# A change to a kernel

A Trainium2 kernel in Tile for eight cores. Each change is traced through the code before it is run; then its result is given, and at the end why.

## The inputs

From the reference program:

~~~python
kernel_name = 'mk_seq_postln_d2_jaxref_r8_b075c5'
~~~

The reference program's inputs, by name, type and shape, before any split over the cores:

~~~text
L0_attn_x: bfloat16 [4, 256, 256]
L0_attn_w_project: bfloat16 [768, 256]
L0_attn_w_out: bfloat16 [256, 256]
L0_ffn_gate_w: bfloat16 [704, 256]
L0_ffn_up_w: bfloat16 [704, 256]
L0_ffn_down_w: bfloat16 [256, 704]
L0_ffn_gate_s: bfloat16 [704]
L0_ffn_up_s: bfloat16 [704]
L0_ffn_down_s: bfloat16 [256]
L1_attn_Wq: bfloat16 [256, 256]
L1_attn_bq: bfloat16 [256]
L1_attn_Wk: bfloat16 [256, 256]
L1_attn_bk: bfloat16 [256]
L1_attn_Wv: bfloat16 [256, 256]
L1_attn_bv: bfloat16 [256]
L1_attn_Wo: bfloat16 [256, 256]
L1_attn_bo: bfloat16 [256]
L1_ffn_W_up: bfloat16 [1024, 256]
L1_ffn_W_gate: bfloat16 [1024, 256]
L1_ffn_W_down: bfloat16 [256, 1024]
~~~

## The kernel

This version passes the check below.

~~~python
import numpy as np
import ml_dtypes
from concourse import bass, mybir
from concourse.masks import make_identity
from concourse.replica_groups import get_cc_xor_peer_info
BF = mybir.dt.bfloat16
F32 = mybir.dt.float32
ALU = mybir.AluOpType
ACTF = mybir.ActivationFunctionType
AX = mybir.AxisListType
NEG = -1.0e9
ALL8 = ("core_a", "core_b", "hbm")
def input_shard_spec():
    return {
        "L0_attn_x": (("core_a", "core_b"), None, None),
        "L0_attn_w_out": (ALL8, None),
        "L0_ffn_gate_w": (ALL8, None),
        "L0_ffn_up_w": (ALL8, None),
        "L0_ffn_down_w": (ALL8, None),
        "L0_ffn_gate_s": (ALL8,),
        "L0_ffn_up_s": (ALL8,),
        "L0_ffn_down_s": (ALL8,),
        "L1_attn_Wq": (ALL8, None),
        "L1_attn_Wk": (ALL8, None),
        "L1_attn_Wv": (ALL8, None),
        "L1_attn_Wo": (ALL8, None),
        "L1_ffn_W_up": (ALL8, None),
        "L1_ffn_W_gate": (ALL8, None),
        "L1_ffn_W_down": (ALL8, None),
    }
GROUPS = ((1, 3), (3, 6), (6, 7), (7, 8))
def group(r):
    return [lo <= r < hi for lo, hi in GROUPS].index(True)
def send_to_rank0(cc, arm, slots, mine, sems):
    core, r = arm.logical % 128, arm.logical % 8
    def to_rank0(i):
        return get_cc_xor_peer_info(core - r + i, i, node_id_4=arm.node_id_4)
    if r:
        peer = to_rank0(r)
        cc.remote_dma(slots[:, r, :], mine[:], remote_sem=sems[group(r)], pid=peer.peer_pid,
                      routing_id=peer.peer_routing_id, dma_engine_mask=peer.peer_dma_mask)
    else:
        for i, (lo, hi) in enumerate(GROUPS):
            cc.wait_inc(sems[i], sum(to_rank0(j).peer_dma_mask.bit_count() for j in range(lo, hi)),
                        acquire=[slots[:, lo:hi, :]])
def kernel(tc, ins, outs):
    nc = tc.nc
    out = outs[0]
    q_i = np.arange(128)
    cst_np = np.zeros((128, 386 + 512), np.float32)
    cst_np[:, 0:128] = np.eye(128)
    cst_np[:, 128:256] = np.where(q_i[None, :] > q_i[:, None], NEG, 0.0)
    cst_np[:, 256:384] = cst_np[:, 128:256].T
    cst_np[17::32, 384] = 1.0
    cst_np[16::32, 385] = -1.0
    for g in range(4):
        cst_np[g, 386 + 128 * g:386 + 128 * (g + 1)] = 1.0
    tbl_np = np.zeros((2, 128, 2), np.float32)
    tbl_np[:, 16::32, 0] = -1.0
    tbl_np[0, 17::32, 0] = NEG
    cst_d = nc.inline_tensor(cst_np.astype(ml_dtypes.bfloat16), name="c_const")
    tbl_d = nc.inline_tensor(tbl_np.astype(ml_dtypes.bfloat16), name="c_masks")
    ET = mybir.EngineType
    import contextlib
    with contextlib.ExitStack() as es:
        sb = es.enter_context(tc.sbuf_pool(name="sb", bufs=1))
        psp = es.enter_context(tc.psum_pool(name="psp", bufs=1))
        A = [psp.tile([128, 512], F32, name=f"psA{j}") for j in range(4)]
        B = [psp.tile([128, 512], F32, name=f"psB{j}") for j in range(4)]
        def bfv(t, j):
            return t[j][:].bitcast(BF)
        r1 = sb.tile([128, 8, 256], BF, name="r1")
        rg = sb.tile([128, 4, 8, 88], BF, name="rg")
        r2 = sb.tile([128, 8, 128], BF, name="r2")
        rqk = sb.tile([128, 4, 8, 64], BF, name="rqk")
        r3 = sb.tile([128, 8, 768], BF, name="r3")
        rs = sb.tile([128, 8, 3], F32, name="rs")
        xr = sb.tile([128, 2, 128], BF, name="xr")
        yall = sb.tile([128, 8, 256], BF, name="yall")
        cc = es.enter_context(tc.collective(
            replica_groups=[list(range(8))],
            shared_outs=[r1[:], rg[:], r2[:], rqk[:], r3[:], rs[:], xr[:], yall[:]], sems=11))
        s1, s2, s3, ss, sx, sy, sz, sw, sv, sg_, sq_ = cc.sems
        es.enter_context(tc.manual_schedule())
        ident = sb.tile([128, 128], BF, name="ident")
        make_identity(nc, ident[:])
        warm = sb.tile([128, 512], BF, name="warm")
        wqp = sb.tile([128, 2, 2, 16, 32], BF, name="wqp")
        v_aug = sb.tile([128, 2, 16, 17], BF, name="v_aug")
        pkq = sb.tile([128, 4, 64], BF, name="pkq")
        ones = sb.tile([128, 128], F32, name="ones")
        ones_row = sb.tile([128, 128], BF, name="ones_row")
        mhalf = sb.tile([128, 1], F32, name="mhalf")
        eps = sb.tile([128, 1], F32, name="eps")
        junk = sb.tile([128, 256], BF, name="junk")
        bpad = sb.tile([128, 2, 128], BF, name="bpad")
        rows = sb.tile([128, 256], BF, name="rows")
        bv_col = sb.tile([128, 2], BF, name="bv_col")
        bv_bc = sb.tile([128, 2, 128], BF, name="bv_bc")
        gs = sb.tile([88, 2], BF, name="gs")
        dsc = sb.tile([32, 1], BF, name="dsc")
        nc.vector.memset(warm[:], 0.0)
        nc.vector.memset(mhalf[:], -0.5)
        nc.vector.memset(eps[:], 1e-5)
        nc.vector.memset(wqp[:], 0.0)
        maxpad = [sb.tile([128, 2, 128], BF, name=f"maxpad{i}") for i in range(4)]
        nc.vector.memset(v_aug[:], 1.0)
        nc.vector.memset(pkq[:], 0.0)
        nc.vector.memset(rows[:], 0.0)
        nc.vector.memset(bpad[:], 0.0)
        for t in maxpad:
            nc.vector.memset(t[:], 0.0)
        nc.gpsimd.dma_start(out=gs[:, 0:1], in_=ins["L0_ffn_gate_s"].rearrange("(p o) -> p o", o=1))
        nc.gpsimd.dma_start(out=gs[:, 1:2], in_=ins["L0_ffn_up_s"].rearrange("(p o) -> p o", o=1))
        nc.gpsimd.dma_start(out=dsc[:], in_=ins["L0_ffn_down_s"].rearrange("(p o) -> p o", o=1))
        for i, n in enumerate(["L1_attn_bq", "L1_attn_bk"]):
            nc.gpsimd.dma_start(out=bpad[0:4, i].rearrange("g (j i) -> g j i", i=32)[:, :, 0:16],
                                in_=ins[n].rearrange("(g j i) -> g j i", j=4, i=16))
        nc.gpsimd.dma_start(out=rows[0:1, :], in_=ins["L1_attn_bo"].rearrange("(o f) -> o f", o=1))
        nc.gpsimd.dma_start(out=bv_col[:], in_=ins["L1_attn_bv"].rearrange("(k p) -> p k", p=128))
        nc.gpsimd.memset(ones[:], 1.0)
        nc.gpsimd.memset(ones_row[:], 1.0)
        def warm_pe(n, t, j, w=512):
            for _ in range(n):
                nc.tensor.matmul(t[j][:, 0:w], warm[:, 0:128], warm[:, 0:w], start=True, stop=True)
        pe_pid = nc.tensor.partition_id()
        h_own, h_oth = nc.tensor.snap(pe_pid & 1), nc.tensor.snap(1 - (pe_pid & 1))
        xv = ins["L0_attn_x"].rearrange("o (h p) f -> (o h) p f", h=2)
        x_all = sb.tile([128, 2, 256], BF, name="x_all")
        cst = sb.tile([128, 386], BF, name="cst")
        sel = sb.tile([128, 512], BF, name="sel")
        tbl = sb.tile([128, 2], BF, name="tbl")
        wp = sb.tile([128, 6, 256], BF, name="wp")
        gw = sb.tile([88, 2, 256], BF, name="gw")
        dw = sb.tile([32, 704], BF, name="dw")
        wsm = sb.tile([32, 5, 256], BF, name="wsm")
        w1 = sb.tile([128, 3, 256], BF, name="w1")
        wpd = ins["L0_attn_w_project"].rearrange("(b p) f -> p b f", p=128)
        nc.sync.dma_start(out=x_all[:], in_=xv.rearrange("h p f -> p h f"))
        nc.scalar.dma_start(out=wp[:, 2:4, :], in_=wpd[:, 2:4, :])
        pid = nc.sync.partition_id()
        hh = nc.sync.snap(pid & 1)
        nc.scalar.dma_start(out=wp[:, 0:2, :], in_=wpd[:, 0:2, :])
        nc.scalar.dma_start(out=cst[:], in_=cst_d[:, 0:386])
        nc.sync.dma_start(out=tbl[:], in_=tbl_d[bass.ds(hh, 1), :, :].rearrange("o p f -> (o p) f"))
        nc.scalar.dma_start(out=wp[:, 4:6, :], in_=wpd[:, 4:6, :])
        nc.scalar.preload_act_table_set("natural_log_exp_and_others")
        nc.sync.dma_start(out=dw[:], in_=ins["L0_ffn_down_w"][:, :])
        nc.sync.dma_start(out=wsm[:, 0, :], in_=ins["L0_attn_w_out"][:, :])
        nc.sync.dma_start(out=w1[:, 0, :], in_=ins["L1_ffn_W_up"][:, :])
        nc.sync.dma_start(out=w1[:, 1, :], in_=ins["L1_ffn_W_gate"][:, :])
        nc.sync.dma_start(out=w1[:, 2, :], in_=ins["L1_ffn_W_down"].rearrange("d (a f) -> (d a) f", a=4))
        nc.sync.dma_start(out=gw[:, 0, :], in_=ins["L0_ffn_gate_w"][:, :])
        nc.sync.dma_start(out=gw[:, 1, :], in_=ins["L0_ffn_up_w"][:, :])
        for i, n in enumerate(["L1_attn_Wq", "L1_attn_Wk", "L1_attn_Wv", "L1_attn_Wo"]):
            nc.sync.dma_start(out=wsm[:, 1 + i, :], in_=ins[n][:, :])
        nc.sync.dma_start(out=sel[:], in_=cst_d[:, 386:898])
        qcol, kcol, kcol_oth = cst[:, 384:385], cst[:, 385:386], tbl[:, 0:1]
        wvT = sb.tile([128, 2, 256], BF, name="wvT")
        pk1 = sb.tile([128, 256], BF, name="pk1")
        pkg = sb.tile([128, 4, 88], BF, name="pkg")
        pk2 = sb.tile([128, 128], BF, name="pk2")
        pk3 = sb.tile([128, 768], BF, name="pk3")
        xT = sb.tile([128, 2, 256], BF, name="xT")
        vcopy, scopy = nc.vector.tensor_copy, nc.scalar.copy
        warm_pe(3, B, 3)
        def t_wp(wi, pt):
            for k in range(2):
                for b in range(2):
                    o0 = (k * 2 + b) * 128
                    nc.tensor.transpose(pt[:, o0:o0 + 128], wp[:, 2 * wi + b, k * 128:(k + 1) * 128], ident[:])
        def wqp_evac(wi, pt):
            vcopy(wqp[:, wi, :, :, 0:16].rearrange("p k h i -> p (k h) i"),
                  pt[:, 0:512].rearrange("p (c i) -> p c i", i=16))
        pt = [bfv(A, 1), bfv(A, 3)]
        x_tok = [x_all[:, bass.ds(h, 1), :].rearrange("p o f -> p (o f)") for h in (h_own, h_oth)]
        for k in range(2):
            for h in range(2):
                nc.tensor.transpose(pt[k][:, h * 128:(h + 1) * 128],
                                    x_tok[h][:, k * 128:(k + 1) * 128], ident[:])
        scopy(xT[:, 0, :], pt[0][:, 0:256])
        vcopy(xT[:, 1, :], pt[1][:, 0:256])
        t_wp(1, bfv(A, 0))
        wqp_evac(1, bfv(A, 0))
        t_wp(0, bfv(A, 2))
        wqp_evac(0, bfv(A, 2))
        def l0_w(wi):
            return lambda k, g: wqp[:, wi, k, 4 * g:4 * g + 4, :].rearrange("p h i -> p (h i)")
        def proj(o, w, gs2, xx, n, biased=False):
            for i, g in enumerate(gs2):
                for k in range(2):
                    nc.tensor.matmul(o[:, i * n:(i + 1) * n], w(k, g), xx(k), start=(k == 0 and not biased),
                                     stop=(k == 1), skip_group_check=biased)
        def bias_qk(t, w, lo, hi, c0=0):
            nc.tensor.matmul(t[:, c0:c0 + hi - lo], bpad[:, w, :], sel[:, lo:hi], start=True, stop=True)
        def vproj(o, xx, wv, biased=False):
            for k in range(2):
                nc.tensor.matmul(o, xx(k), wv(k), start=(k == 0 and not biased), stop=(k == 1),
                                 skip_group_check=biased)
        class Attn:
            QB = (7, 7, 0, 0)
            def __init__(self, L, bank):
                self.bank = bank
                self.qT = [sb.tile([128, 2, 128], BF, name=f"qT{L}{h}") for h in range(2)]
                self.kT = [sb.tile([128, 2, 256], BF, name=f"kT{L}{h}") for h in range(2)]
                self.q2 = [sb.tile([128, 2, 128], BF, name=f"q2{L}{i}") for i in range(4)]
                self.pT = [sb.tile([128, 2, 2, 128], BF, name=f"pT{L}{i}") for i in range(8)]
                self.att = [sb.tile([128, 128], BF, name=f"att{L}{h}") for h in range(2)]
                self.attT = [sb.tile([128, 128], BF, name=f"attT{L}{h}") for h in range(2)]
                self.rc = [sb.tile([128, 8], F32, name=f"rc{L}{h}") for h in range(2)]
            def ev_q(self, hf, pp, act):
                src = pp.rearrange("p (g q) -> p g q", g=2)
                if act:
                    nc.scalar.activation(self.qT[hf][:], src, ACTF.Identity, bias=qcol)
                else:
                    nc.vector.tensor_scalar(self.qT[hf][:], src, qcol, None, ALU.add)
            def ev_k(self, hf, b, src, act):
                dst, col = self.kT[hf][:, :, b * 128:(b + 1) * 128], kcol_oth if b else kcol
                if act:
                    nc.scalar.activation(dst, src, ACTF.Identity, bias=col)
                else:
                    nc.vector.tensor_scalar(dst, src, col, None, ALU.add)
            def mask(self, i, st):
                m = cst[:, 128 * (1 + st):128 * (2 + st)]
                nc.tensor.matmul(self.bank[i][:].rearrange("p (g k) -> p g k", g=2)[:, :, 0:128], ident[:],
                                 m[:, None, :].broadcast_to((128, 2, 128)), start=True, stop=True)
            def S1(self, i, g2):
                hf, j = divmod(i, 4)
                pr = slice(32 * j, 32 * j + 32)
                nc.tensor.matmul(self.bank[i][:, g2 * 256:(g2 + 1) * 256], self.qT[hf][pr, g2, :],
                                 self.kT[hf][pr, g2, :], start=False, stop=True, skip_group_check=True)
            def S(self, ii):
                for g2 in range(2):
                    for i in ii:
                        self.S1(i, g2)
            def ST1(self, i, g2, b):
                hf, j = divmod(i, 4)
                pr = slice(32 * j, 32 * j + 32)
                c0 = (g2 * 2 + b) * 128
                nc.tensor.matmul(self.bank[i][:, c0:c0 + 128], self.kT[hf][pr, g2, b * 128:(b + 1) * 128],
                                 self.q2[self.stage(i)][pr, g2, :], start=False, stop=True, skip_group_check=True)
            def S_ST(self, i, ii):
                for g2 in range(2):
                    self.S1(i, g2)
                    for b in range(2):
                        self.ST1(ii, g2, b)
            def rmax(self, i):
                c0 = 32 * (i % 4) + 16
                nc.vector.tensor_reduce(maxpad[self.stage(i)][:, :, c0:c0 + 1],
                                        self.bank[i][:].rearrange("p (g k) -> p g k", g=2), AX.X, ALU.max)
            def stage(self, i):
                return i // 2
            def qmm(self, s):
                nc.tensor.matmul(self.bank[self.QB[s]][:, 0:256], ident[:], self.qT[s // 2][:].rearrange("p g q -> p (g q)"),
                                 start=True, stop=True)
            def maxmm(self, s):
                t = self.bank[self.QB[s]]
                for g2 in range(2):
                    nc.tensor.matmul(t[:, g2 * 128:(g2 + 1) * 128], maxpad[s][:, g2, :], ident[:],
                                     start=False, stop=True, skip_group_check=True)
            def ev_q2(self, s, copy):
                pr = slice(64 * (s % 2), 64 * (s % 2) + 64)
                copy(self.q2[s][pr].rearrange("p g q -> p (g q)"), self.bank[self.QB[s]][pr, 0:256])
            def ST(self, ii):
                for g2 in range(2):
                    for b in range(2):
                        for i in ii:
                            self.ST1(i, g2, b)
            def exp(self, i):
                nc.scalar.activation(self.pT[i][:].rearrange("p g b q -> p (g b q)"), self.bank[i][:],
                                     ACTF.Exp, scale=0.25)
            def pv(self, pp, i):
                ov = pp[:, 0:256].rearrange("p (h i) -> p h i", i=32)
                hf, j = divmod(i, 4)
                for g2 in range(2):
                    hl = g2 * 4 + j
                    for b in range(2):
                        nc.tensor.matmul(ov[:, hl, 0:17], self.pT[i][:, g2, b, :],
                                         v_aug[:, b, 8 * hf + hl, :], start=(b == 0), stop=(b == 1))
            def core(self, v, pack, pack2, pack3, resid, wo, borow):
                bank = self.bank
                rmax, mask, ST, exp = self.rmax, lambda i: self.mask(i, 1), self.ST, self.exp
                rmax(0)
                mask(0)
                self.mask(4, 0)
                self.mask(5, 0)
                self.qmm(0)
                rmax(1)
                self.maxmm(0)
                mask(1)
                self.mask(6, 0)
                self.ev_q2(0, scopy)
                self.S((4, 5, 6))
                rmax(2)
                ST((0, 1))
                exp(0)
                rmax(3)
                self.maxmm(1)
                self.ev_q2(1, scopy)
                exp(1)
                mask(2)
                mask(3)
                rmax(4)
                mask(4)
                self.qmm(2)
                self.mask(7, 0)
                rmax(5)
                self.maxmm(2)
                mask(5)
                self.ev_q2(2, scopy)
                self.S_ST(7, 2)
                ST((3,))
                exp(2)
                exp(3)
                rmax(6)
                rmax(7)
                ST((4, 5))
                exp(4)
                exp(5)
                v(bank[1], 0)
                self.maxmm(3)
                self.ev_q2(3, vcopy)
                mask(6)
                mask(7)
                v(bank[1], 1)
                ST((6, 7))
                exp(6)
                exp(7)
                vcopy(v_aug[:].rearrange("p b h i -> p (b h) i")[:, :, 0:16],
                      bank[1][:].rearrange("p (c i) -> p c i", i=16))
                pack()
                for i in range(4):
                    self.pv(bank[0], i)
                for i in range(4, 8):
                    self.pv(bank[5], i)
                y = bank[2][:, 0:256]
                nc.tensor.matmul(y, ident[:], resid, start=True, stop=False)
                if borow is not None:
                    nc.tensor.matmul(y, ones_row[:], borow, start=False, stop=False)
                    for k in range(2):
                        nc.tensor.matmul(y, bv_bc[:, k, :], wo(k), start=False, stop=False)
                else:
                    warm_pe(1, bank, 1)
                self.norm(bank[0], 0)
                self.norm(bank[5], 1)
                pack2()
                self.attt(bank[1], 0, vcopy)
                self.attt(bank[6], 1, vcopy)
                nc.tensor.matmul(y, self.attT[0][:], wo(0), start=False, stop=False)
                nc.tensor.matmul(y, self.attT[1][:], wo(1), start=False, stop=True)
                pack3()
                warm_pe(5, bank, 5)
                return y
            def norm(self, pp, hf):
                ov = pp[:, 0:256].rearrange("p (h i) -> p h i", i=32)
                nc.vector.reciprocal(self.rc[hf][:], ov[:, :, 16])
                nc.vector.tensor_tensor(self.att[hf][:].rearrange("p (h i) -> p h i", i=16), ov[:, :, 0:16],
                                        self.rc[hf][:, :, None].broadcast_to((128, 8, 16)), ALU.mult)
            def attt(self, t, hf, copy):
                pt = t[:].bitcast(BF)[:, 0:128]
                nc.tensor.transpose(pt, self.att[hf][:], ident[:])
                copy(self.attT[hf][:], pt)
        lnc = [0]
        def ln_stats(y):
            lnc[0] += 1
            n = lnc[0]
            st = sb.tile([128, 6], F32, name=f"st{n}")
            mv = sb.tile([128, 2], F32, name=f"mv{n}")
            ve = sb.tile([128, 1], F32, name=f"ve{n}")
            rstd = sb.tile([128, 1], F32, name=f"rstd{n}")
            nc.vector.bn_stats(st[:], y)
            nc.vector.bn_aggr(mv[:], st[:])
            nc.scalar.activation(ve[:], mv[:, 1:2], ACTF.Ln, bias=eps[:])
            nc.scalar.activation(rstd[:], ve[:], ACTF.Exp, scale=-0.5)
            return mv, rstd
        def ln_apply(y, mv, rstd, name):
            xn = sb.tile([128, 256], BF, name=name)
            nc.vector.tensor_scalar(xn[:], y, mv[:, 0:1], rstd[:], ALU.subtract, ALU.mult)
            return xn
        def transpose_x(xn, name, t, j):
            xt = sb.tile([128, 2, 128], BF, name=name)
            pt = bfv(t, j)
            for k in range(2):
                nc.tensor.transpose(pt[:, k * 128:(k + 1) * 128], xn[:, k * 128:(k + 1) * 128], ident[:])
            vcopy(xt[:].rearrange("p k q -> p (k q)"), pt[:, 0:256])
            return xt
        at = Attn(0, [A[0], A[1], A[2], A[3], B[0], B[2], B[3], B[1]])
        xk = lambda k: xT[:, k, :]
        xl = lambda k: xT[:, k, 0:128]
        xo = lambda k: xT[:, k, 128:256]
        proj(B[0][:, 0:256], l0_w(1), (0, 1), xl, 128)
        proj(B[2][:, 0:256], l0_w(0), (0, 1), xl, 128)
        proj(B[3][:, 0:256], l0_w(1), (0, 1), xo, 128)
        kv = lambda t, h: t[:, 256 * h:256 * (h + 1)].rearrange("p (g k) -> p g k", g=2)
        at.ev_k(0, 0, kv(B[0], 0), False)
        at.ev_q(0, B[2][:, 0:256], True)
        at.ev_k(0, 1, kv(B[3], 0), False)
        at.mask(0, 0)
        at.mask(1, 0)
        t_wp(2, bfv(A, 3))
        vcopy(wvT[:].rearrange("p k o -> p (k o)"), bfv(A, 3)[:, 0:512])
        diag = sb.tile([88, 2, 88], BF, name="diag")
        diagd = sb.tile([32, 32], BF, name="diagd")
        part = sb.tile([128, 3], F32, name="part")
        nc.gpsimd.tensor_scalar(diagd[:], ident[0:32, 0:32], dsc[:], None, ALU.mult)
        p1 = B[1]
        for k in range(2):
            nc.tensor.matmul(p1[:, k * 32:(k + 1) * 32], wsm[:, 0, k * 128:(k + 1) * 128], ident[0:32, 0:32],
                             start=True, stop=True)
        for m in range(6):
            c0 = 128 * m if m < 5 else 576
            nc.tensor.matmul(p1[:, 64 + m * 32:64 + (m + 1) * 32], dw[:, c0:c0 + 128], diagd[:],
                             start=True, stop=True)
        scopy(pk1[:], p1[:, 0:256])
        nc.gpsimd.memset(pk1[0:64, 224:256], 0.0)
        at.S((0,))
        at.S((1,))
        proj(B[0][:, 256:512], l0_w(1), (2, 3), xl, 128)
        proj(B[2][:, 256:512], l0_w(0), (2, 3), xl, 128)
        at.mask(2, 0)
        at.mask(3, 0)
        at.S((2, 3))
        proj(B[3][:, 256:512], l0_w(1), (2, 3), xo, 128)
        at.ev_k(1, 0, kv(B[0], 1), True)
        at.ev_q(1, B[2][:, 256:512], True)
        at.ev_k(1, 1, kv(B[3], 1), True)
        def gather(dst, src, sem, pat):
            inc = cc.remote_dma_broadcast_einops(dst[:], src[:], remote_sem=sem, repeat=pat)
            cc.wait_inc(sem, inc, acquire=[dst[:]])
        gather(r1, pk1, s1, "R p f -> S p R f")
        for w in range(2):
            nc.gpsimd.tensor_scalar(diag[:, w, :], ident[0:88, 0:88], gs[:, w:w + 1], None, ALU.mult)
        def scale_part(w):
            nc.scalar.activation(junk[:], w1[:, w, :], ACTF.Abs, accum_out=part[:, w:w + 1])
        def l0_v(t, b):
            vproj(t[:, b * 256:(b + 1) * 256], lambda k: xT[:, k, b * 128:(b + 1) * 128], lambda k: wvT[:, k, :])
        nc.gpsimd.memset(yall[:], 0.0)
        nc.gpsimd.tensor_copy(bv_bc[:], bv_col[:, :, None].broadcast_to((128, 2, 128)))
        def l0_pack():
            for w in range(2):
                for k in range(2):
                    o0 = (w * 2 + k) * 88
                    nc.tensor.matmul(B[0][:, o0:o0 + 88], gw[:, w, k * 128:(k + 1) * 128], diag[:, w, :],
                                     start=True, stop=True)
            for w in range(4):
                for k in range(2):
                    o0 = (w * 2 + k) * 32
                    nc.tensor.matmul(A[3][:, o0:o0 + 32], wsm[:, 1 + w, k * 128:(k + 1) * 128], ident[0:32, 0:32],
                                     start=True, stop=True)
        def l0_pack2():
            scopy(pkg[:].rearrange("p c f -> p (c f)"), B[0][:, 0:352])
            gather(rg, pkg, sg_, "R p c f -> S p c R f")
            scale_part(0)
        def l0_pack3():
            scale_part(1)
            scale_part(2)
            gather(rs, part, ss, "R p f -> S p R f")
        def packs_qkvo():
            t = A[3]
            vcopy(pkq[:].rearrange("p c (h i) -> p (c h) i", i=32)[:, :, 0:16],
                  t[:, 0:128].rearrange("p (c i) -> p c i", i=16))
            vcopy(pk2[:], t[:, 128:256])
            gather(rqk, pkq, sq_, "R p c f -> S p c R f")
            gather(r2, pk2, s2, "R p f -> S p R f")
        y = at.core(l0_v, l0_pack, l0_pack2, l0_pack3, x_tok[0], lambda hf: r1[:, :, hf * 32:(hf + 1) * 32], None)
        tot = sb.tile([128, 3], F32, name="tot")
        scl = sb.tile([128, 3], F32, name="scl")
        thp = sb.tile([128, 3], F32, name="thp")
        thn = sb.tile([128, 3], F32, name="thn")
        sgd = sb.tile([128, 1], F32, name="sgd")
        tg = sb.tile([128, 3, 256], BF, name="tg")
        tl = sb.tile([128, 3, 256], BF, name="tl")
        mv, rstd = ln_stats(y)
        packs_qkvo()
        nc.scalar.preload_act_table(ACTF.Silu)
        x1 = ln_apply(y, mv, rstd, "x1")
        x1T = transpose_x(x1, "x1T", B, 0)
        def rgw(w, k, f0):
            return rg[:, w * 2 + k].rearrange("p r f -> p (r f)")[:, f0:f0 + 128]
        def gu(o, w, m):
            f0 = 128 * m if m < 5 else 576
            for k in range(2):
                nc.tensor.matmul(o, rgw(w, k, f0), x1T[:, k, :], start=(k == 0), stop=(k == 1))
        sg = sb.tile([128, 768], BF, name="sg")
        h0 = sb.tile([128, 768], BF, name="h0")
        gb, ub = (A[1], B[1], A[2]), (B[2], B[0], A[0])
        nc.vector.tensor_reduce(tot[:], rs[:].rearrange("p r w -> p w r"), AX.X, ALU.add)
        for c in range(3):
            for w, pp in ((0, gb[c]), (1, ub[c])):
                for mm in range(2):
                    gu(pp[:, mm * 128:(mm + 1) * 128], w, 2 * c + mm)
            if c == 0:
                nc.tensor.matmul(A[3][:, 508:511], ones[:], tot[:], start=True, stop=True)
        for c in range(3):
            cs = slice(c * 256, (c + 1) * 256)
            nc.scalar.activation(sg[:, cs], gb[c][:, 0:256], ACTF.Silu)
        def tern_lo(w):
            nc.vector.tensor_scalar(tl[:, w, :], w1[:, w, :], thn[:, w:w + 1], None, ALU.is_lt)
        def tern(w):
            nc.vector.scalar_tensor_tensor(tg[:, w, :], w1[:, w, :], thp[:, w:w + 1], tl[:, w, :],
                                           ALU.is_gt, ALU.subtract)
        TT = lambda c: nc.vector.tensor_tensor(h0[:, c * 256:(c + 1) * 256], ub[c][:, 0:256],
                                               sg[:, c * 256:(c + 1) * 256], ALU.mult)
        TT(0)
        nc.vector.tensor_scalar(scl[:], A[3][:, 508:511], 1.0 / (1024 * 256), 1e-8, ALU.mult, ALU.add)
        nc.vector.tensor_scalar(thn[:], scl[:], -0.5, None, ALU.mult)
        nc.vector.tensor_scalar(thp[:], scl[:], 0.5, None, ALU.mult)
        TT(1)
        TT(2)
        for w in (1, 2):
            nc.gpsimd.tensor_scalar(tl[:, w, :], w1[:, w, :], thn[:, w:w + 1], None, ALU.is_lt)
        tern_lo(0)
        tern(1)
        nc.scalar.preload_act_table_set("natural_log_exp_and_others")
        y = B[3][:, 0:256]
        nc.tensor.matmul(y, ident[:], x1[:], start=True, stop=False)
        for m in range(6):
            nc.tensor.matmul(y, h0[:, m * 128:(m + 1) * 128],
                             r1[:, :, 64 + m * 32:64 + (m + 1) * 32], start=False, stop=(m == 5))
        bias_qk(A[0], 1, 0, 512)
        bias_qk(A[1], 0, 0, 256)
        bias_qk(A[2], 1, 0, 256)
        bias_qk(B[2], 1, 256, 512)
        warm_pe(5, B, 1)
        at = Attn(1, [B[0], B[1], B[2], B[3], A[0], A[1], A[2], A[3]])
        mv, rstd = ln_stats(y)
        tern(2)
        tern(0)
        p3 = bfv(A, 3)
        for w in (1, 2, 0):
            for k in range(2):
                o0 = (w * 2 + k) * 128
                nc.tensor.transpose(p3[:, o0:o0 + 128], tg[:, w, k * 128:(k + 1) * 128], ident[:])
        def p3_evac(w):
            if w < 2:
                scopy(pk3[:, 256 * w:256 * (w + 1)], p3[:, 256 * w:256 * (w + 1)])
            else:
                scopy(pk3[:, 512:768].rearrange("p (a b d) -> p b d a", a=4, b=2),
                      p3[:, 512:768].rearrange("p (b d a) -> p b d a", b=2, a=4))
        x2 = ln_apply(y, mv, rstd, "x2")
        x2T = transpose_x(x2, "x2T", B, 0)
        bias_qk(B[3], 0, 256, 512)
        for arm in tc.SwitchCoreId([mybir.EngineType.Pool], n=512):
            peer = get_cc_xor_peer_info(arm.logical % 128, 1, node_id_4=arm.node_id_4)
            cc.remote_dma(xr[:], x2T[:], remote_sem=sx, pid=peer.peer_pid, routing_id=peer.peer_routing_id,
                          dma_engine_mask=peer.peer_dma_mask)
        cc.wait_inc(sx, 16, acquire=[xr[:]])
        xl = lambda k: x2T[:, k, :]
        xo = lambda k: xr[:, k, :]
        def l1_w(w):
            return lambda k, g: rqk[:, 2 * w + k, 2 * g:2 * g + 2, :].rearrange("p r f -> p (r f)")
        wv1 = lambda k: r2[:, :, k * 32:(k + 1) * 32]
        gv = lambda t, h: t[:, 256 * h:256 * (h + 1)].rearrange("p (g k) -> p g k", g=2)
        proj(A[0][:, 0:256], l1_w(1), (0, 1), xl, 128, True)
        proj(A[1][:, 0:256], l1_w(0), (0, 1), xl, 128, True)
        proj(B[2][:, 0:256], l1_w(1), (2, 3), xl, 128, True)
        at.ev_k(0, 0, gv(A[0], 0), False)
        at.ev_q(0, A[1][:, 0:256], True)
        at.mask(0, 0)
        at.mask(1, 0)
        proj(A[2][:, 0:256], l1_w(1), (0, 1), xo, 128, True)
        at.ev_k(0, 1, gv(A[2], 0), False)
        at.ev_k(1, 0, gv(B[2], 0), True)
        proj(B[3][:, 0:256], l1_w(0), (2, 3), xl, 128, True)
        at.ev_q(1, B[3][:, 0:256], True)
        p3_evac(0)
        p3_evac(1)
        proj(A[0][:, 256:512], l1_w(1), (2, 3), xo, 128, True)
        at.S((0,))
        at.S((1,))
        at.ev_k(1, 1, gv(A[0], 1), True)
        p3_evac(2)
        gather(r3, pk3, s3, "R p f -> S p R f")
        at.mask(2, 0)
        at.mask(3, 0)
        at.S((2, 3))
        def l1_v(t, b):
            vproj(t[:, b * 256:(b + 1) * 256], xo if b else xl, wv1)
        none = lambda: None
        y = at.core(l1_v, none, none, none, x2[:], lambda hf: r2[:, :, 64 + hf * 32:64 + (hf + 1) * 32], rows[:])
        nc.gpsimd.tensor_tensor(sgd[:], scl[:, 1:2], scl[:, 2:3], ALU.mult)
        mv, rstd = ln_stats(y)
        nc.scalar.preload_act_table(ACTF.Silu)
        x3 = ln_apply(y, mv, rstd, "x3")
        x3T = transpose_x(x3, "x3T", A, 0)
        h1 = sb.tile([128, 1024], BF, name="h1")
        s1t = sb.tile([128, 1024], BF, name="s1t")
        for c in range(4):
            pu, pg = A[c], B[c]
            for w, pp in ((0, pu), (1, pg)):
                for mm in range(2):
                    for k in range(2):
                        c0 = (w * 2 + k) * 128
                        nc.tensor.matmul(pp[:, mm * 128:(mm + 1) * 128], r3[:, 2 * c + mm, c0:c0 + 128], x3T[:, k, :],
                                         start=(k == 0), stop=(k == 1))
            cs = slice(c * 256, (c + 1) * 256)
            nc.scalar.activation(s1t[:, cs], pu[:, 0:256], ACTF.Silu, scale=scl[:, 0:1])
            nc.vector.scalar_tensor_tensor(h1[:, cs], pg[:, 0:256], sgd[:], s1t[:, cs], ALU.mult, ALU.mult)
        nc.scalar.preload_act_table_set("natural_log_exp_and_others")
        y = A[0][:, 256:512]
        nc.tensor.matmul(y, ident[:], x3[:], start=True, stop=False)
        for m in range(8):
            nc.tensor.matmul(y, h1[:, m * 128:(m + 1) * 128],
                             r3[:, :, 512 + m * 32:512 + (m + 1) * 32], start=False, stop=(m == 7))
        mv, rstd = ln_stats(y)
        x4 = ln_apply(y, mv, rstd, "x4")
        for arm in tc.SwitchCoreId([mybir.EngineType.Pool], n=512):
            send_to_rank0(cc, arm, yall, x4, (sy, sz, sw, sv))
        ov = out.rearrange("b (h p) f -> p (b h) f", h=2)
        nc.scalar.dma_start(out=ov[:, 0, :], in_=x4[:])
        nc.sync.dma_start(out=ov[:, 1:3, :], in_=yall[:, 1:3, :])
        nc.scalar.dma_start(out=ov[:, 3:6, :], in_=yall[:, 3:6, :])
        nc.sync.dma_start(out=ov[:, 6, :], in_=yall[:, 6, :])
        nc.scalar.dma_start(out=ov[:, 7, :], in_=yall[:, 7, :])
~~~

## The check

Each version is built for the chip and then run in the instruction-level simulator with its race detector on. The run must end, and the outputs must be finite and agree with the reference within bounds. A version can fail by a data race, a semaphore race, a deadlock, NaN or inf, wrong values, a read of memory that it has not written, or a refusal by the build. The simulator fills memory that was never written with NaN and refuses most reads of bytes that still belong to an earlier tile. Tile gives a tile its slot at its first write; tiles of one tag take their slots in the order in which the code first writes them, while other ready work may be reordered; a deadlock over slots is found when the kernel is built. The race detector takes semaphore waits and drains, with what follows from them, as order. Queue order serves between TensorE's matmuls and transposes, except in the row-tile case below; on another engine it does not order a compute instruction's write after an earlier compute instruction's read, whatever the distance. It also counts as data races, when nothing orders them, two engines on one PSUM bank and 32-partition quadrant, reads included; two matmuls from different row tiles of one tiling mode into one bank and quadrant; and two Pool instructions in which different Q7 cores both read or both write the same 16 partitions, the cores being counted from each operand's start partition. A wait on an engine's compute instruction covers its earlier compute instructions. Most reads of SBUF or PSUM bytes last written under another tensor's name are refused, padding included.

## Change 1, to the kernel above

~~~diff
--- before.py
+++ after.py
@@ -334,7 +334,7 @@
                 for i in range(4, 8):
                     self.pv(bank[5], i)
                 y = bank[2][:, 0:256]
-                nc.tensor.matmul(y, ident[:], resid, start=True, stop=False)
+                nc.tensor.matmul(y, resid[0], resid[1], start=True, stop=False)
                 if borow is not None:
                     nc.tensor.matmul(y, ones_row[:], borow, start=False, stop=False)
                     for k in range(2):
@@ -360,6 +360,8 @@
                 pt = t[:].bitcast(BF)[:, 0:128]
                 nc.tensor.transpose(pt, self.att[hf][:], ident[:])
                 copy(self.attT[hf][:], pt)
+        def bfo(t):
+            return t[:].bitcast(BF)
         lnc = [0]
         def ln_stats(y):
             lnc[0] += 1
@@ -377,13 +379,19 @@
             xn = sb.tile([128, 256], BF, name=name)
             nc.vector.tensor_scalar(xn[:], y, mv[:, 0:1], rstd[:], ALU.subtract, ALU.mult)
             return xn
-        def transpose_x(xn, name, t, j):
-            xt = sb.tile([128, 2, 128], BF, name=name)
-            pt = bfv(t, j)
+        def ln_center(y, mv, n):
+            yc = sb.tile([128, 256], BF, name=f"yc{n}")
+            nc.vector.tensor_scalar(yc[:], y, mv[:, 0:1], None, ALU.subtract)
+            return yc
+        def ln_transpose(yc, rstd, n, t):
+            dg = sb.tile([128, 128], BF, name=f"dg{n}")
+            xt = sb.tile([128, 2, 128], BF, name=f"xT{n}")
+            nc.vector.tensor_scalar(dg[:], ident[:], rstd[:], None, ALU.mult)
             for k in range(2):
-                nc.tensor.transpose(pt[:, k * 128:(k + 1) * 128], xn[:, k * 128:(k + 1) * 128], ident[:])
-            vcopy(xt[:].rearrange("p k q -> p (k q)"), pt[:, 0:256])
-            return xt
+                nc.tensor.matmul(t[:, k * 128:(k + 1) * 128], yc[:, k * 128:(k + 1) * 128], dg[:], start=True, stop=True)
+            return dg, xt
+        def ln_copy(xt, t):
+            vcopy(xt[:].rearrange("p k q -> p (k q)"), t[:, 0:256])
         at = Attn(0, [A[0], A[1], A[2], A[3], B[0], B[2], B[3], B[1]])
         xk = lambda k: xT[:, k, :]
         xl = lambda k: xT[:, k, 0:128]
@@ -462,7 +470,7 @@
             vcopy(pk2[:], t[:, 128:256])
             gather(rqk, pkq, sq_, "R p c f -> S p c R f")
             gather(r2, pk2, s2, "R p f -> S p R f")
-        y = at.core(l0_v, l0_pack, l0_pack2, l0_pack3, x_tok[0], lambda hf: r1[:, :, hf * 32:(hf + 1) * 32], None)
+        y = at.core(l0_v, l0_pack, l0_pack2, l0_pack3, (ident[:], x_tok[0]), lambda hf: r1[:, :, hf * 32:(hf + 1) * 32], None)
         tot = sb.tile([128, 3], F32, name="tot")
         scl = sb.tile([128, 3], F32, name="scl")
         thp = sb.tile([128, 3], F32, name="thp")
@@ -471,10 +479,11 @@
         tg = sb.tile([128, 3, 256], BF, name="tg")
         tl = sb.tile([128, 3, 256], BF, name="tl")
         mv, rstd = ln_stats(y)
+        nc.scalar.preload_act_table(ACTF.Silu)
+        yc1 = ln_center(y, mv, 1)
+        dg1, x1T = ln_transpose(yc1, rstd, 1, bfo(B[0]))
         packs_qkvo()
-        nc.scalar.preload_act_table(ACTF.Silu)
-        x1 = ln_apply(y, mv, rstd, "x1")
-        x1T = transpose_x(x1, "x1T", B, 0)
+        ln_copy(x1T, bfo(B[0]))
         def rgw(w, k, f0):
             return rg[:, w * 2 + k].rearrange("p r f -> p (r f)")[:, f0:f0 + 128]
         def gu(o, w, m):
@@ -513,7 +522,7 @@
         tern(1)
         nc.scalar.preload_act_table_set("natural_log_exp_and_others")
         y = B[3][:, 0:256]
-        nc.tensor.matmul(y, ident[:], x1[:], start=True, stop=False)
+        nc.tensor.matmul(y, dg1[:], yc1[:], start=True, stop=False)
         for m in range(6):
             nc.tensor.matmul(y, h0[:, m * 128:(m + 1) * 128],
                              r1[:, :, 64 + m * 32:64 + (m + 1) * 32], start=False, stop=(m == 5))
@@ -524,10 +533,8 @@
         warm_pe(5, B, 1)
         at = Attn(1, [B[0], B[1], B[2], B[3], A[0], A[1], A[2], A[3]])
         mv, rstd = ln_stats(y)
-        tern(2)
-        tern(0)
         p3 = bfv(A, 3)
-        for w in (1, 2, 0):
+        def p3_mm(w):
             for k in range(2):
                 o0 = (w * 2 + k) * 128
                 nc.tensor.transpose(p3[:, o0:o0 + 128], tg[:, w, k * 128:(k + 1) * 128], ident[:])
@@ -537,9 +544,14 @@
             else:
                 scopy(pk3[:, 512:768].rearrange("p (a b d) -> p b d a", a=4, b=2),
                       p3[:, 512:768].rearrange("p (b d a) -> p b d a", b=2, a=4))
-        x2 = ln_apply(y, mv, rstd, "x2")
-        x2T = transpose_x(x2, "x2T", B, 0)
+        p3_mm(1)
+        yc2 = ln_center(y, mv, 2)
+        dg2, x2T = ln_transpose(yc2, rstd, 2, bfo(B[0]))
+        tern(2)
+        ln_copy(x2T, bfo(B[0]))
+        tern(0)
         bias_qk(B[3], 0, 256, 512)
+        p3_mm(2)
         for arm in tc.SwitchCoreId([mybir.EngineType.Pool], n=512):
             peer = get_cc_xor_peer_info(arm.logical % 128, 1, node_id_4=arm.node_id_4)
             cc.remote_dma(xr[:], x2T[:], remote_sem=sx, pid=peer.peer_pid, routing_id=peer.peer_routing_id,
@@ -554,6 +566,7 @@
         proj(A[0][:, 0:256], l1_w(1), (0, 1), xl, 128, True)
         proj(A[1][:, 0:256], l1_w(0), (0, 1), xl, 128, True)
         proj(B[2][:, 0:256], l1_w(1), (2, 3), xl, 128, True)
+        p3_mm(0)
         at.ev_k(0, 0, gv(A[0], 0), False)
         at.ev_q(0, A[1][:, 0:256], True)
         at.mask(0, 0)
@@ -563,13 +576,13 @@
         at.ev_k(1, 0, gv(B[2], 0), True)
         proj(B[3][:, 0:256], l1_w(0), (2, 3), xl, 128, True)
         at.ev_q(1, B[3][:, 0:256], True)
-        p3_evac(0)
         p3_evac(1)
+        p3_evac(2)
         proj(A[0][:, 256:512], l1_w(1), (2, 3), xo, 128, True)
         at.S((0,))
         at.S((1,))
         at.ev_k(1, 1, gv(A[0], 1), True)
-        p3_evac(2)
+        p3_evac(0)
         gather(r3, pk3, s3, "R p f -> S p R f")
         at.mask(2, 0)
         at.mask(3, 0)
@@ -577,12 +590,13 @@
         def l1_v(t, b):
             vproj(t[:, b * 256:(b + 1) * 256], xo if b else xl, wv1)
         none = lambda: None
-        y = at.core(l1_v, none, none, none, x2[:], lambda hf: r2[:, :, 64 + hf * 32:64 + (hf + 1) * 32], rows[:])
+        y = at.core(l1_v, none, none, none, (dg2[:], yc2[:]), lambda hf: r2[:, :, 64 + hf * 32:64 + (hf + 1) * 32], rows[:])
         nc.gpsimd.tensor_tensor(sgd[:], scl[:, 1:2], scl[:, 2:3], ALU.mult)
         mv, rstd = ln_stats(y)
         nc.scalar.preload_act_table(ACTF.Silu)
-        x3 = ln_apply(y, mv, rstd, "x3")
-        x3T = transpose_x(x3, "x3T", A, 0)
+        yc3 = ln_center(y, mv, 3)
+        dg3, x3T = ln_transpose(yc3, rstd, 3, bfo(A[0]))
+        ln_copy(x3T, bfo(A[0]))
         h1 = sb.tile([128, 1024], BF, name="h1")
         s1t = sb.tile([128, 1024], BF, name="s1t")
         for c in range(4):
@@ -598,7 +612,7 @@
             nc.vector.scalar_tensor_tensor(h1[:, cs], pg[:, 0:256], sgd[:], s1t[:, cs], ALU.mult, ALU.mult)
         nc.scalar.preload_act_table_set("natural_log_exp_and_others")
         y = A[0][:, 256:512]
-        nc.tensor.matmul(y, ident[:], x3[:], start=True, stop=False)
+        nc.tensor.matmul(y, dg3[:], yc3[:], start=True, stop=False)
         for m in range(8):
             nc.tensor.matmul(y, h1[:, m * 128:(m + 1) * 128],
                              r3[:, :, 512 + m * 32:512 + (m + 1) * 32], start=False, stop=(m == 7))
~~~

### Trace

1. The hunks in order:
 - `core`: the opening matmul of `y` takes `resid[0], resid[1]` in place of `ident[:], resid`. Bank touched: `bank[2]`.
 - New `bfo(t)` returns `t[:].bitcast(BF)`.
 - `transpose_x` is replaced by `ln_center` (tile `yc{n}`), `ln_transpose` (tiles `dg{n}` and `xT{n}`, two matmuls into `t`) and `ln_copy`.
 - The L0 `core` call passes `(ident[:], x_tok[0])`.
 - After the first `ln_stats`: preload, centre, transpose into `bfo(B[0])`, then `packs_qkvo`, then `ln_copy`.
 - The FFN residual uses `dg1, yc1` in `B[3]`.
 - `tern(2)`, `tern(0)` and the `p3` transposes are split and interleaved, all on `A[3]`. The second LN goes through `bfo(B[0])`.
 - `p3_mm(0)` is placed after three projections, and the `p3_evac` order becomes 1, 2, 0.
 - The L1 `core` call passes `(dg2[:], yc2[:])`.
 - The third LN goes through `bfo(A[0])`, and the last residual uses `dg3, yc3`.

2. Is the algebra of the new residual right? A matmul computes lhsT.T @ rhs. With `dg[p,q] = ident[p,q] * rstd[p]`, `dg.T @ yc` gives row q as rstd[q] * yc[q,:], which is the old normalised row. The shapes are [128,128] and [128,256], so the output is [128,256]. In L0, `ident.T @ x_tok[0]` is unchanged. The arithmetic holds up to bf16 rounding of `rstd` and `yc`.

3. Is the new transposition right in value? `yc[:, k*128:(k+1)*128]` is stationary and `dg` is moving. Output [f,q] = sum over p of yc[p,f] * dg[p,q] = yc[q,f] * rstd[q]. For k=0 the columns are 0:128 and for k=1 they are 128:256. `ln_copy` reads 0:256 into `xt` viewed as (k q). The indexing matches the old `x1T`.

4. Is each operand of that instruction legal? The line is `nc.tensor.matmul(t[:, k * 128:(k + 1) * 128], yc[...], dg[:], start=True, stop=True)`. The callers pass `bfo(B[0])`, `bfo(B[0])` and `bfo(A[0])`. `A` and `B` are `psp.tile([128, 512], F32, ...)`, so `bfo` turns [128,512] fp32 into [128,1024] bf16. The destination of k=0 is therefore 128 bf16 elements, 256 bytes, in PSUM.
 The removed code also wrote a bf16 view, but with `nc.tensor.transpose`, whose output is of the input dtype. The new instruction is an ordinary matmul that multiplies and sums. The Trainium skill's PSUM page gives TensorE's PSUM write on trn2 as fp32 only, with transposes as the single exception, writing the input dtype uncast.

5. Could this matmul be turned into a transpose on the way? The moving operand is `dg`, a scaled diagonal, not `ident`, and no transpose flag is given. A transpose does not multiply by rstd, so treating it as one would lose the scale. No printed line sets a transpose mode.

6. Do the other matmuls show a bf16 destination? `warm_pe` writes `t[j][:, 0:w]`, fp32. `proj` gets `B[0][:, 0:256]`, fp32. `l0_pack` writes `B[0]` and `A[3]`, fp32. `S1`, `ST1`, `pv`, `gu` and `bias_qk` all write fp32 tiles. Every bf16 view in the earlier version (among them `bfv(A,1)`, `bfv(A,0)`, `p3`, the `pt` in `attt`) is written by `nc.tensor.transpose`. So the three calls in `ln_transpose` are the only bf16-output matmuls, and the rule of step 4 falls on them when the first, for n=1, is emitted or lowered. Whether the refusal is an assertion of the instruction builder or a low-precision accumulation check is not printed.

7. The remaining places. Does `B[0]` hold live data at the first LN? `scopy(pkg..., B[0][:, 0:352])` in `l0_pack2` is its last reader, written earlier in `core`; L0's `y` is `bank[2]` = `A[2]`. `packs_qkvo` reads `A[3]` only, so moving it between matmul and copy disturbs nothing in `B[0]`. `gu` writes `B[0]` as `ub[1]` after `ln_copy`. Tile's dependencies carry the waits.

8. Second LN: `y` is in `B[3]`; `yc2` reads it before `bias_qk(B[3], 0, 256, 512)` overwrites it. `B[0]` was last read by `TT(1)`, earlier in program order. These are tracked accesses of one tile.

9. The `p3` split: `p3_mm(1)` needs `tg[:,1]`, written by `tern(1)` earlier. `p3_mm(2)` follows `tern(2)`, and `p3_mm(0)` follows `tern(0)`. `tl[:,2]` comes from the Pool loop and `tl[:,0]` from `tern_lo(0)`, both above. Column ranges are (w*2+k)*128: w=1 has 256:512, w=2 has 512:768, w=0 has 0:256. Each transpose clears bits over the bank, but nothing in `A[3]` accumulates then. `p3_evac(1)`, `(2)`, `(0)` each follow their own writes, and `gather(r3, ...)` follows all three. `mask(7, 0)` on `A[3]` comes later, in `core`. The `scl` read of `A[3][:, 508:511]` precedes the first `p3_mm`.

10. Names: `yc1..3`, `dg1..3` and `xT1..3` are new and distinct from `xT`, `qT00` and the like. `dg2` and `yc2` live until the L1 `core` reads them, each with its own slot. The third LN reads `B[2]` and writes `A[0]`; columns 256:512 of `A[0]` take the last `y` after the copy and the Silu read. SBUF growth is three 256-byte `dg` tiles per partition, since `yc` and `xT` replace tiles of equal size.

11. Weighing: dataflow, order and values hold. The one fault is the ordinary matmul whose PSUM output is bf16, which trn2 does not allow outside transposes. It is certain on every schedule and met when the kernel is built, before any simulation. Some doubt remains, since the builder's own check is not printed. The forecast is a refusal by the build at `ln_transpose`.

Verdict before the run: the build refuses it (chance of passing: 13 in 100).

### Result

The version was refused by the build.

~~~text
AssertionError: matmul output must be fp32 out.dtype=bfloat16
~~~

## Trying a fix

Step 4 found it: `out.dtype=bfloat16` is the type of `t` in the ordinary matmuls of `ln_transpose`, coming from `bfo`. All three calls and `ln_copy` share that helper, so returning the fp32 tile view there mends every place and keeps the scaled diagonal.

~~~diff
--- before.py
+++ after.py
@@ -362,5 +362,5 @@
                 copy(self.attT[hf][:], pt)
         def bfo(t):
-            return t[:].bitcast(BF)
+            return t[:]
         lnc = [0]
         def ln_stats(y):
~~~

Each output becomes fp32, columns 0:256, which is half of one bank; `ln_copy` reads the same columns and casts to bf16. `B[0]` and `A[0]` hold nothing live there, and the last `y` takes `A[0]` columns 256:512 only later. The remaining risk is the bounds, since `rstd` is rounded to bf16 in `dg`, or a fault in the split `p3` order that the refusal hid. A pass is likely. Chance of passing: 88 in 100.

The patched version passed the check.

The run confirms that an fp32 destination cures the fault, and that the split `p3` order and `rstd` rounded to bf16 in `dg` pass the bounds; the patched version was not run on a chip. No order is added and nothing of the change is given up. The name `bfo` no longer fits, since it now returns the fp32 view; the calls could pass views of `B[0]` and `A[0]` directly.

## Why change 1 failed

The rule is in the message, and the Trainium skill's PSUM page states the same for trn2: TensorE writes fp32 to PSUM, transposes alone writing their input dtype. The removed `transpose_x` also wrote a bf16 view, `pt = bfv(t, j)`, but through `nc.tensor.transpose`, the exception. The scaled diagonal `dg` needs a real product, so the exception no longer applied.

On a chip. The build refuses this version, so no program exists and nothing reaches a chip.

The trace in hindsight. The forecast was right. Step 4 decided it, by setting the fp32-only write against the destination that `bfo` gives; step 6 confirmed that the kernel's other bf16 PSUM views are filled by `nc.tensor.transpose`. Step 7 holds: in L0 `bank[4]` is `B[0]`, `exp(4)` reads it earlier, and nothing in `core` uses it after the `scopy` in `l0_pack2`. Step 1's "all on `A[3]`" is true of the `p3` transposes only, since `tern` works on SBUF tiles; nothing later in the trace rests on it. The message settles the doubt left in step 6: an assertion on the matmul's output dtype. The patched version's pass bears out steps 2 and 3 within the check's bounds.

To carry over. When a PE transpose is replaced by a matmul with a scaled diagonal, check the destination's dtype: on trn2 a bf16 view of a PSUM bank is legal for the transpose of bf16 data, while the matmul must write fp32.
